# A change to a kernel

A Trainium2 kernel in raw Bass. Each change is traced through the code before it is run; then its result is given, and at the end why.

## The inputs

From the reference program:

~~~python
kernel_name = 'mk_prb_d1_jaxref_r8_5d4ddb'
_drawn_inputs = setup_inputs
def setup_inputs(seed: int=0):
    np.random.seed(seed)
    _w = jnp.asarray
    def _L0_attn_setup():
        import jax, jax.numpy as jnp
        import numpy as np
        B, S, D = (2, 256, 128)
        H, DH = (16, 64)
        SCALE = DH ** (-0.5)
        key = jax.random.key(seed)
        ks = jax.random.split(key, 5)
        def w(k, shape):
            return jax.random.normal(k, shape, dtype=jnp.float32) * 0.02
        return {'x': jax.random.normal(ks[0], (B, S, D), dtype=jnp.float32), 'Wq': w(ks[1], (D, H * DH)), 'Wk': w(ks[2], (D, H * DH)), 'Wv': w(ks[3], (D, H * DH)), 'Wo': w(ks[4], (H * DH, D)), 'bo': jnp.zeros((D,), dtype=jnp.float32)}
    _L0_attn_in = _L0_attn_setup()
    def _L0_ffn_setup():
        import jax, jax.numpy as jnp
        import numpy as np
        B, T, D, E = (4, 128, 128, 8)
        HD = 4 * D
        key = jax.random.key(seed)
        k1, k2, k3, k4 = jax.random.split(key, 4)
        std = 0.5 * D ** (-0.5)
        bound = 3.0 ** 0.5 * std
        x = jax.random.normal(k1, (B, T, D), dtype=jnp.float32)
        router_w = jax.random.normal(k2, (E, D), dtype=jnp.float32) * 0.02
        expert_fc = jax.random.uniform(k3, (E, D, HD), dtype=jnp.float32, minval=-bound, maxval=bound)
        expert_proj = jax.random.normal(k4, (E, D, HD), dtype=jnp.float32) * 0.02
        return {'x': x, 'router_w': router_w, 'expert_fc': expert_fc, 'expert_proj': expert_proj}
    _L0_ffn_in = _L0_ffn_setup()
    _d = {'L0_attn_x': _L0_attn_in['x'], 'L0_attn_Wq': _L0_attn_in['Wq'], 'L0_attn_Wk': _L0_attn_in['Wk'], 'L0_attn_Wv': _L0_attn_in['Wv'], 'L0_attn_Wo': _L0_attn_in['Wo'], 'L0_attn_bo': _L0_attn_in['bo'], 'L0_ffn_router_w': _L0_ffn_in['router_w'], 'L0_ffn_expert_fc': _L0_ffn_in['expert_fc'], 'L0_ffn_expert_proj': _L0_ffn_in['expert_proj']}
    _x0 = _d['L0_attn_x']
    _d['L0_attn_x'] = jax.random.normal(jax.random.fold_in(jax.random.key(seed), 1), (1, 2048, 128), dtype=_x0.dtype)
    del _x0
    return _d
def setup_inputs(seed=0):
    import zlib
    import numpy as np
    out = dict(_drawn_inputs(seed))
    spreads = {'L0_attn_bo': (0.0, 0.316)}
    factors = {'L0_attn_Wq': 8.0, 'L0_attn_Wk': 8.0, 'L0_attn_Wv': 8.0, 'L0_attn_Wo': 8.0}
    for name, (base, spread) in spreads.items():
        noise = np.random.default_rng([zlib.crc32(name.encode()), seed]).standard_normal(out[name].shape)
        drawn = base * np.exp(spread * noise) if base else spread * noise
        out[name] = jnp.asarray(drawn.astype(out[name].dtype))
    for name, factor in factors.items():
        out[name] = (out[name] * factor).astype(out[name].dtype)
    return out
~~~

## The kernel

This version passes the check below. Parts that the changes do not touch are left out, as marked.

~~~python
from contextlib import ExitStack
import numpy as np
import concourse.bass as bass
from concourse import mybir
F32 = mybir.dt.float32
F32R = mybir.dt.float32r
U32 = mybir.dt.uint32
I32 = mybir.dt.int32
ALU = mybir.AluOpType
ACT = mybir.ActivationFunctionType
AX = mybir.AxisListType
S, D, H, DH = 2048, 128, 16, 64
E, HD = 8, 512
P = 128
NT = S // P
QB = 512
JB = S // QB
TB = QB // P
PAIRS = H // 2
NB = PAIRS * JB
NC = HD // P
SCALE = DH ** -0.5
EPS = 1e-5
class Lin:
    def __init__(self, off, coef=0, i=None):
        self.off, self.coef, self.i = off, (coef if i is not None else 0), i
    def __add__(self, k):
        return Lin(self.off + k, self.coef, self.i)
    def __sub__(self, k):
        return self + (-k)
    def __floordiv__(self, k):
        assert self.coef % k == 0
        return Lin(self.off // k, self.coef // k, self.i)
    def __mod__(self, k):
        assert self.coef % k == 0
        return self.off % k
    def place(self, a, r=0):
        v = a * self.off + r
        return v if self.i is None else self.i * (a * self.coef) + v
    def times(self, a, r=0):
        assert self.i is None or a * self.off + r >= 1
        return self.place(a, r)
def wait(eng, sem, value):
    if isinstance(value, int) and value <= 0:
        return
    eng.wait_ge(sem, value)
# ... lines 47 to 49 left out
UNITS = 16
RING = 4
AT_DEN, AT_KV, AT_Q, AT_WO, AT_NM, AT_T = 2, (4, 10), 6, 8, 12, 13
# ... lines 53 to 59 left out
def layer(nc, x, wq, wk, wv, wo, bo, router_wT, fc, projT, out):
    with ExitStack() as ctx:
        def sb(name, shape, dt=F32):
            return ctx.enter_context(nc.sbuf_tensor(name, shape, dt))
        def sem(name):
            return ctx.enter_context(nc.semaphore(name))
        def bank(name, n=1):
            return ctx.enter_context(nc.psum_tensor(name, [P, n * QB], F32))
        Y = sb("Y", [P, NT, D])
        xT, xhi, xlo = sb("xT", [P, S]), sb("xhi", [P, S], F32R), sb("xlo", [P, S], F32R)
        ident, ones = sb("ident", [P, P]), sb("ones", [P, P])
        own = [slice(0, DH), slice(DH, P)]
        other = [slice(DH, P), slice(0, DH)]
        maxrow = [slice(DH, DH + 1), slice(0, 1)]
        K1, K2 = ([[sb(f"{n}_{k}{h}", [P, S], F32R) for h in range(2)] for k in range(2)] for n in ("K1", "K2"))
        Q1, Q2 = ([[sb(f"{n}_{k}{h}", [P, QB], F32R) for h in range(2)] for k in range(JB)] for n in ("Q1", "Q2"))
        V = [sb(f"V{k}", [P, NT, P]) for k in range(2)]
        qhi, qlo, khi, klo = (sb(n, [P, QB], F32R) for n in ("qhi", "qlo", "khi", "klo"))
        wraw = [sb(f"wraw{k}", [P, 3, P]) for k in range(2)]
        whi = [sb(f"whi{k}", [P, 2, P], F32R) for k in range(2)]
        wlo = [sb(f"wlo{k}", [P, 2, P], F32R) for k in range(2)]
        wo_s = [sb(f"wo{k}", [P, D]) for k in range(2)]
# ... lines 82 to 88 stand in the diff
        top, slot = sb("top", [P, NT]), sb("slot", [P, NT], U32)
        tiles_of, end, start_ = (sb(n_, [P, E]) for n_ in ("tiles_of", "end", "start"))
        past, owner, owner_i = sb("past", [P, TILES, E]), sb("owner", [P, TILES]), sb("owner_i", [P, TILES], I32)
        before_p, gate = sb("before_p", [P, P]), sb("gate", [P, E, NT])
        falling, tokens_in, tile_no, one_e = (
            sb(n_, [P, k]) for n_, k in (("falling", E), ("tokens_in", NT), ("tile_no", TILES), ("one_e", E)))
        tok, tokT, w1, w2 = sb("tok", [P, D]), sb("tokT", [P, P]), sb("w1", [P, HD]), sb("w2", [P, NC, D])
        up, hid, res = sb("up", [P, NC * P]), sb("hid", [P, NC * P]), sb("res", [P, D])
        sorted_x = nc.dram_tensor("sorted_x", (TILES * P, D), F32, kind="Internal").ap()
        sorted_y = nc.dram_tensor("sorted_y", (TILES * P, D), F32, kind="Internal").ap()
        osb, rd, on = sb("osb", [P, QB]), sb("rd", [P, QB]), sb("on", [P, QB])
        mx, nm = sb("mx", [P, 2, UNITS]), sb("nm", [P, 2, UNITS // 2])
        mrow = sb("mrow", [UNITS // 2, P], F32R)
        MB = [bank(f"MB{k}", 2) for k in range(2)]
        SB = [bank(f"SB{h}") for h in range(2)]
        OB, XB = bank("OB"), bank("XB")
        t_s, t_m, t_pv, t_q, t_k, t_v, t_den, t_wo, t_nm = (
            sem(f"t_{n}") for n in ("s", "m", "pv", "q", "k", "v", "den", "wo", "nm"))
        a_e, a_o, a_q, a_k, a_w, a_v, a_nm = (sem(f"a_{n}") for n in ("e", "o", "q", "k", "w", "v", "nm"))
        v_m, v_nm, v_q, v_k, v_w, v_a, v_rd, v_y = (
# ... lines 109 to 122 stand in the diff
            g = UNITS + kt + LEAD
            return n + g // UNITS, g % UNITS
        def added(n, kt):
            return n.times(NT - 1, max(kt, 1))
        def kv_jobs(n):
            j = n % JB
            return [("k" if j < 2 else "v", n // JB + 1, 2 * (j % 2) + c) for c in range(2)]
        def schedule(eng, first, block, last):
            first()
            block(Lin(0))
            with eng.Fori(0, TURNS) as i:
                for b in range(1, LOOP + 1):
                    block(Lin(b, LOOP, i))
            for n in range(1 + LOOP * TURNS, NB):
                block(Lin(n))
            last()
        def before(n, limit):
            return n.i is not None or n.off < limit
        def q_ready(eng, m):
# ... lines 142 to 147 stand in the diff
            return a[:, j * TB:(j + 1) * TB, :]
        def over(a, n):
            return a.unsqueeze(2).to_broadcast([P, a.shape[1], n])
        def under(a, n):
            return a.unsqueeze(1).to_broadcast([P, n, a.shape[1]])
        def has_tile(n):
            return n.i is not None or 0 < n.off <= TILES
        with nc.Block() as block:
            @block.sync
            def _(sp):
                def load_w(pair):
                    k, cols = pair % 2, bass.ds(address(sp, pair.place(P)), P)
                    wait(sp, t_v, pair.times(JB, -JB))
                    for n, w in enumerate((wq, wk, wv)):
                        sp.dma_start(wraw[k][:, n, :], w[:, cols]).then_inc(d_w[k], 16)
                def load_wo(pair):
                    rows = bass.ds(address(sp, pair.place(P)), P)
                    if pair.i is not None or pair.off:
                        wait(sp, t_wo, pair.times(JB, 1 - JB))
                    sp.dma_start(wo_s[pair % 2][:, :], wo[rows, :]).then_inc(d_wo[pair % 2], 16)
                def copy(dst, src, s):
                    sp.dma_start(dst.bitcast(F32), src.bitcast(F32)).then_inc(s, 16)
                def spread_q(m):
                    k = m % JB
                    wait(sp, v_q, m.times(1, 1))
                    for h in range(2):
                        copy(Q1[k][h][own[h], :], qhi[own[h], :], d_q[k])
                        copy(Q2[k][h][own[h], :], qhi[own[h], :], d_q[k])
                        copy(Q1[k][h][other[h], :], qlo[own[h], :], d_q[k])
                def spread_k(pair, c):
                    k, q = pair % 2, slice(c * QB, (c + 1) * QB)
                    wait(sp, v_k, pair.times(JB, c + 1))
                    for h in range(2):
# ... lines 181 to 186 stand in the diff
                    wait(sp, g_c, 1)
                    for h in range(2):
                        copy(Q2[k][h][maxrow[h], :], mrow[h * TB:(h + 1) * TB, :], d_nm[k])
                def load_tile(r):
                    e = sp.value_load(owner_i[0:1, bass.ds(r.place(1), 1)], min_val=0, max_val=E - 1)
                    sp.dma_start(tok[:, :], sorted_x[bass.ds(r.place(P), P), :]).then_inc(d_tile, 16)
                    sp.dma_start(w1[:, :], fc[bass.ds(e, 1), :, :].rearrange("e d h -> d (e h)")).then_inc(d_tile, 16)
                    sp.dma_start(w2[:, :, :], projT[bass.ds(e, 1), :, :].rearrange("e (c p) d -> p (e c) d", p=P))\
                      .then_inc(d_tile, 16)
                def store_tile(r):
                    wait(sp, a_res, r.times(1, 1))
                    sp.dma_start(sorted_y[bass.ds(r.place(P), P), :], res[:, :]).then_inc(d_res, 16)
                def first():
                    xv = x.rearrange("o (t p) d -> p (o t) d", p=P)
                    for j in range(JB):
                        sp.dma_start(chunk(Y, j), chunk(xv, j)).then_inc(d_x[j], 16)
# ... lines 203 to 215 stand in the diff
                    pair = n // JB
                    if has_tile(n):
# ... lines 218 to 234 stand in the diff
                        place_max(n + 1)
                def last():
                    ov = out.rearrange("o (t p) d -> p (o t) d", p=P)
                    for j in range(JB):
                        sp.wait_ge(v_y, NB - JB + j + 1)
                        sp.dma_start(ov[:, j * TB:(j + 1) * TB, :], Y[:, j * TB:(j + 1) * TB, :]).then_inc(d_out, 16)
                    sp.wait_ge(d_out, 16 * JB)
                schedule(sp, first, one, last)
            @block.gpsimd
            def _(pool):
                def add(n, kt):
# ... lines 246 to 252 left out
                    pool.tensor_tensor(a[:, :], src[:, :], EX[1][kt % RING][:, :], ALU.add).then_inc(g_a, 1)
                def normalise(n):
                    wait(pool, v_rd, n.times(1, 1))
                    wait(pool, a_o, n.times(1, 1))
                    pool.tensor_tensor(on[:, :], osb[:, :], rd[:, :], ALU.mult).then_inc(g_on, 1)
                def square(r):
                    wait(pool, a_up, r.times(1, 1))
                    pool.tensor_tensor(hid[:, :], up[:, :], up[:, :], ALU.mult).then_inc(g_hid, 1)
                def indexed(k):
                    return bass.IndirectOffsetOnAxis(ap=slot[:, k:k + 1], axis=0)
                def sort_tokens(ks):
                    pool.wait_ge(v_slot, 1)
                    pool.wait_ge(d_res, 16)
                    for k in ks:
                        pool.indirect_dma_start(sorted_x, indexed(k), xn[:, k, :], None).then_inc(d_sort, 16)
                def fetch_results(ks):
                    pool.wait_ge(d_res, 16 * (TILES + 1))
                    pool.wait_ge(t_pv, NT * (NB - JB))
                    for k in ks:
                        pool.indirect_dma_start(V[0][:, k, :], None, sorted_y, indexed(k)).then_inc(d_back, 16)
                def first():
                    pool.memset(res[:, :], 0.0).then_inc(g_i, 1)
                    pool.memset(eps[:, :], EPS).then_inc(g_i, 1)
                    pool.memset(ident[:, :], 0.0).then_inc(g_i, 1)
                    pool.wait_ge(g_i, 3)
                    pool.affine_select(out=ident[:, :], in_=ident[:, :], compare_op=ALU.not_equal, fill=1.0,
                                       base=0, pattern=[[-1, P]], channel_multiplier=1).then_inc(g_i, 1)
                    pool.memset(ones[:, :], 1.0).then_inc(g_i, 1)
                    pool.wait_ge(g_i, 5)
# ... lines 282 to 286 left out
                    for a, n, step, base in ((falling, E, -1, E), (tokens_in, NT, P, 0), (tile_no, TILES, 1, 0)):
                        ins = pool.iota(a[:, :], [[step, n]], base=base, channel_multiplier=0,
                                        allow_small_or_imprecise_dtypes=True)
                    ins.then_inc(g_i, 1)
                    pool.wait_ge(g_i, 6)
                    ins = []
                    for h in range(2):
                        for k in range(2):
                            pool.memset(K2[k][h][other[h], :].bitcast(F32), 0.0)
                        for k in range(JB):
                            ins.append(pool.memset(Q2[k][h][other[h], :].bitcast(F32), 0.0))
                    ins[-1].then_inc(g_c, 1)
                    pool.wait_ge(g_c, 1)
                    for h in range(2):
                        for k in range(2):
                            ins = pool.memset(K2[k][h][maxrow[h], :].bitcast(F32), 1.0)
                    ins.then_inc(g_c, 1)
# ... lines 304 to 310 stand in the diff
                        add(n, kt)
                        if kt == 5 and not (n.i is None and n.off == 0):
                            normalise(n - 1)
                        if kt == AT_UP + 1 and has_tile(n):
                            square(n - 1)
                        if kt >= 8 and n.i is None and n.off == 0:
                            sort_tokens((2 * kt - NT, 2 * kt - NT + 1))
                        if n.i is None and n.off == NB - JB:
                            fetch_results((kt,) if kt > 1 else (0, 1))
                schedule(pool, first, one, lambda: normalise(Lin(NB - 1)))
            @block.scalar
            def _(act):
                def exps(n, kt):
                    for h in range(2):
# ... lines 325 to 329 left out
                        act.activation(EX[h][kt % RING][:, :], SB[h][:, :], ACT.Exp).then_inc(a_e, 1)
                def split_w(pair):
                    k = pair % 2
                    wait(act, d_w[k], (pair // 2).times(48, 48))
                    wait(act, t_q, pair.times(JB, -JB))
                    act.activation(whi[k][:, :, :], wraw[k][:, 0:2, :], ACT.Copy).then_inc(a_w, 1)
                def high_q(m, XB=XB):
                    wait(act, t_q, m.times(1, 1))
                    if before(m, 1) and m.i is None:
                        pass
                    else:
                        q_ready(act, m - 1)
                    act.activation(qhi[:, :], XB[:, :], ACT.Copy, scale=SCALE).then_inc(a_q, 1)
                def kv(kind, pair, c, XB=XB):
                    if kind == "k":
                        wait(act, t_k, pair.times(JB, c + 1))
                        if c:
                            wait(act, d_k[pair % 2], (pair // 2).times(JB * KD, c * KD))
                        elif not (pair.i is None and pair.off == 0):
                            k_ready(act, pair - 1)
                        act.activation(khi[:, :], XB[:, :], ACT.Copy).then_inc(a_k, 1)
                    else:
                        wait(act, t_v, pair.times(JB, c + 1))
                        wait(act, t_pv, pair.times(NT * JB, 1 - NT * JB))
                        act.activation(V[pair % 2][:, c * TB:(c + 1) * TB, :].rearrange("p t d -> p (t d)"), XB[:, :],
                                       ACT.Copy).then_inc(a_v, 1)
                def max_rows(m):
                    wait(act, t_nm, m.times(1, 1))
                    if not (m.i is None and m.off == 0):
                        old = m - 1
                        wait(act, d_nm[old % JB], (old // JB).times(32, 32))
                    act.activation(mrow[:, :], XB[0:UNITS // 2, 0:P], ACT.Copy).then_inc(a_nm, 1)
                def take_o(n):
# ... lines 363 to 381 stand in the diff
                def rectify(r):
                    wait(act, t_up, r.times(1, 1))
                    act.activation(up[:, :], XB[:, :], ACT.Relu).then_inc(a_up, 1)
                def take_result(r):
                    wait(act, t_down, r.times(1, 1))
# ... lines 387 to 401 stand in the diff
                            if kind == "v":
                                kv("v", Lin(0), c)
                            else:
                                high_q(Lin(c))
                    max_rows(Lin(0))
                def one(n):
                    for kt in range(NT):
# ... lines 409 to 416 left out
                        if kt == 0 and not (n.i is None and n.off == 0):
                            take_o(n - 1)
                        if kt == 1 and n % JB == 0 and before(n, NB - JB):
                            split_w(n // JB + 1)
                        if kt in AT_KV and before(n, NB - JB):
                            kv(*kv_jobs(n)[AT_KV.index(kt)])
                        if kt == AT_Q and before(n, NB - 3):
                            high_q(n + 3)
                        if kt == AT_T and before(n, NB - 1):
                            max_rows(n + 1)
# ... lines 427 to 435 stand in the diff
                    dve.tensor_reduce(nm[:, m % 2, :], mx[:, m % 2, :].rearrange("p (a b) -> p a b", b=2), AX.X,
                                      ALU.max, negate=True).then_inc(v_nm, 1)
                def add(n, kt):
                    a = acc[0][n % 2]
                    wait(dve, a_e, n.times(2 * NT, 2 * kt + 1))
                    if kt == 1:
                        src = EX[0][0]
                    else:
                        wait(dve, v_a, n.times(NT - 1, kt - 1))
                        src = a
                    dve.tensor_tensor(a[:, :], src[:, :], EX[0][kt % RING][:, :], ALU.add).then_inc(v_a, 1)
                def low_w(pair):
# ... lines 448 to 472 stand in the diff
                    ins.then_inc(v_r, 1)
                    dve.wait_ge(v_r, routed[0])
                def choose():
                    logit = XB[:, 0:NT * E].rearrange("p (t e) -> p e t", e=E)
                    by_tile = logit.rearrange("p e t -> p t e")
                    dve.wait_ge(t_lg, 1)
                    dve.wait_ge(g_i, 6)
                    step(dve.tensor_reduce(top[:, :], by_tile, AX.X, ALU.max))
                    step(dve.tensor_tensor(pick[:, :, :], logit, under(top[:, :], E), ALU.is_equal))
                    step(dve.tensor_tensor(pick[:, :, :], pick[:, :, :], over(falling[:, :], NT), ALU.mult))
                    step(dve.tensor_reduce(top[:, :], pick[:, :, :].rearrange("p e t -> p t e"), AX.X, ALU.max))
# ... lines 484 to 507 left out
                def take_back(j):
                    dve.wait_ge(d_back, 16 * NT)
                    dve.wait_ge(v_y, NB - JB)
                    dve.tensor_tensor(chunk(Y, j), chunk(Y, j), chunk(V[0], j), ALU.add).then_inc(v_back, 1)
                def low_q(m, XB=XB):
                    wait(dve, a_q, m.times(1, 1))
                    dve.scalar_tensor_tensor(out=qlo[:, :], in0=XB[:, :], scalar=SCALE, in1=qhi[:, :],
                                             op0=ALU.mult, op1=ALU.subtract).then_inc(v_q, 1)
                def low_k(pair, c, XB=XB):
                    wait(dve, a_k, pair.times(JB, c + 1))
                    dve.tensor_tensor(klo[:, :], XB[:, :], khi[:, :], ALU.subtract).then_inc(v_k, 1)
                def invert(n):
                    wait(dve, t_den, n.times(1, 1))
                    dve.reciprocal(rd[:, :], XB[:, :]).then_inc(v_rd, 1)
                def sum_up(n):
                    wait(dve, t_wo, n.times(1, 1))
                    if n.i is None and n.off == NB - JB:
                        dve.wait_ge(v_back, JB)
# ... lines 526 to 545 stand in the diff
                    for u in range(LEAD - 1):
                        maxima(Lin(1), u)
                def one(n):
                    start = n.i is None and n.off == 0
                    for kt in range(NT):
                        m, u = unit(n, kt - 1)
                        if before(m, NB):
                            maxima(m, u)
                        if kt > 1:
                            add(n, kt - 1)
                        if kt == 0 and not start:
                            add(n - 1, NT - 1)
# ... lines 558 to 561 left out
                        if kt in AT_KV and before(n, NB - JB):
                            kind, pair, c = kv_jobs(n)[AT_KV.index(kt)]
# ... lines 564 to 573 left out
                        if kt == AT_WO:
                            if start:
                                dve.wait_ge(g_y, JB)
                            else:
                                sum_up(n - 1)
                        if kt == AT_NM and before(n, NB - 1):
                            minus_max(n + 1)
                def last():
                    add(Lin(NB - 1), NT - 1)
                    invert(Lin(NB - 1))
                    sum_up(Lin(NB - 1))
                schedule(dve, first, one, last)
            @block.tensor
            def _(pe):
                freed = [None]
                def take_spare(sem_, value):
                    if freed[0]:
# ... lines 591 to 601 stand in the diff
                    pe.wait_ge(d_c, 32)
                    for k in range(NT):
                        mm = pe.matmul(XB[:, k * E:(k + 1) * E], xT[:, k * P:(k + 1) * P], rw[:, :], start=True, stop=True)
                    mm.then_inc(t_lg, 1)
                def ranks():
                    take_spare(v_mask, 2)
                    pe.wait_ge(g_i, 6)
# ... lines 609 to 612 left out
                def turn_tokens(r):
                    take_spare(a_tok, r.times(1, 1))
                    wait(pe, d_tile, r.times(48, 48))
                    pe.transpose(XB[:, 0:P], tok[:, :], ident[:, :]).then_inc(t_tok, 1)
                def expert_up(r):
                    take_spare(a_up, r.times(1, 1))
                    wait(pe, a_tok, r.times(1, 1))
                    for c in range(NC):
                        mm = pe.matmul(XB[:, c * P:(c + 1) * P], w1[:, c * P:(c + 1) * P], tokT[:, :], start=True, stop=True)
                    mm.then_inc(t_up, 1)
                def expert_down(r):
                    take_spare(a_res, r.times(1, 1))
                    wait(pe, g_hid, r.times(1, 1))
                    for c in range(NC):
                        mm = pe.matmul(XB[:, 0:D], hid[:, c * P:(c + 1) * P], w2[:, c, :], start=(c == 0), stop=(c == NC - 1))
                    mm.then_inc(t_down, 1)
                def scores(n, kt):
                    par, k, keys = (n // JB) % 2, n % JB, slice(kt * P, (kt + 1) * P)
                    for h in range(2):
                        wait(pe, a_e, n.times(2 * NT, 2 * kt + h - 1))
                        if kt == 0:
                            q_ready(pe, n)
                        pe.matmul(SB[h][:, :], K1[par][h][:, keys], Q1[k][h][:, :], start=True, stop=False)
                        if kt == 0 and h == 0:
# ... lines 637 to 652 stand in the diff
                    wait(pe, a_e, n.times(2 * NT, 2 * kt + 2))
                    if kt == 0:
                        wait(pe, a_o, n.times(1))
                        wait(pe, a_v, (n // JB).times(JB, JB))
                    for h in range(2):
                        mm = pe.matmul(OB[own[h], :], V[(n // JB) % 2][:, kt, own[h]], EX[h][kt % RING][:, :],
                                       start=(kt == 0), stop=(kt == NT - 1))
                    mm.then_inc(t_pv, 1)
                def split_product(w, par, c, XB):
                    q = slice(c * QB, (c + 1) * QB)
                    pe.matmul(XB[:, :], whi[par][:, w, :], xhi[:, q], start=True, stop=False)
                    pe.matmul(XB[:, :], wlo[par][:, w, :], xhi[:, q], start=False, stop=False)
                    return pe.matmul(XB[:, :], whi[par][:, w, :], xlo[:, q], start=False, stop=True)
                def make_q(m, bank=XB):
                    if bank is XB:
                        take_spare(v_q, m.times(1, 1))
                    wait(pe, v_w, (m // JB).times(1, 1))
                    split_product(0, (m // JB) % 2, m % JB, bank).then_inc(t_q, 1)
                def make_kv(kind, pair, c, bank=XB):
                    if kind == "k":
# ... lines 673 to 675 left out
                        split_product(1, pair % 2, c, bank).then_inc(t_k, 1)
                    else:
                        take_spare(a_v, pair.times(JB, c + 1))
                        wait(pe, d_w[pair % 2], (pair // 2).times(48, 48))
                        for k in range(TB):
                            tok = slice((c * TB + k) * P, (c * TB + k + 1) * P)
                            mm = pe.matmul(XB[:, k * P:(k + 1) * P], xT[:, tok], wraw[pair % 2][:, 2, :],
                                           start=True, stop=True)
                        mm.then_inc(t_v, 1)
                def denominators(n):
# ... lines 686 to 688 left out
                    for h in range(2):
                        mm = pe.matmul(XB[own[h], :], ones[:, 0:DH], acc[h][n % 2][:, :], start=True, stop=True)
                    mm.then_inc(t_den, 1)
                def project(n):
# ... lines 693 to 696 left out
                    for q in range(TB):
                        mm = pe.matmul(XB[:, q * P:(q + 1) * P], on[:, q * P:(q + 1) * P], wo_s[pair % 2][:, :],
                                       start=True, stop=True)
                    mm.then_inc(t_wo, 1)
                def turn_max(m):
                    take_spare(a_nm, m.times(1, 1))
                    wait(pe, v_nm, m.times(1, 1))
                    pe.transpose(XB[0:UNITS // 2, 0:P], nm[:, m % 2, :], ident[:, :]).then_inc(t_nm, 1)
                def first():
                    pe.wait_ge(g_i, 4)
                    for j in range(JB + 1):
                        if j < JB:
                            turn_x(j)
# ... lines 710 to 719 stand in the diff
                                make_kv("v", Lin(0), c)
                            else:
                                make_q(Lin(c))
                    turn_max(Lin(0))
                    for u in range(LEAD):
                        max_unit(Lin(1), u)
                def one(n):
                    start = n.i is None and n.off == 0
                    if n.i is not None and n.off == 1:
# ... lines 729 to 770 left out
def kernel(L0_attn_x, L0_attn_Wq, L0_attn_Wk, L0_attn_Wv, L0_attn_Wo, L0_attn_bo, L0_ffn_router_w, L0_ffn_expert_fc,
# ... lines 772 to 775 left out
    ins = {
# ... lines 777 to 780 left out
    ins = {n: np.ascontiguousarray(a) for n, a in ins.items()}
# ... lines 782 to 786 left out
~~~

## The check

Each version is built for the chip and then run in the instruction-level simulator with its race detector on. The run must end, and the outputs must be finite and agree with the reference within bounds. A version can fail by a data race, a semaphore race, a deadlock, NaN or inf, wrong values, a read of memory that it has not written, or a refusal by the build. The simulator fills memory that was never written with NaN and refuses most reads of bytes that still belong to an earlier tile.

## Change 1, to the kernel above

~~~diff
--- before.py
+++ after.py
@@ -82,7 +82,8 @@
         EX = [[sb(f"ex{h}{k}", [P, QB]) for k in range(RING)] for h in range(2)]
         acc = [[sb(f"acc{h}{k}", [P, QB]) for k in range(2)] for h in range(2)]
         xn = V[1]
-        mean, var, std, rstd = (sb(n_, [P, NT]) for n_ in ("mean", "var", "std", "rstd"))
+        total_x, minus_mean, var, std, rstd, shift = (
+            sb(n_, [P, NT]) for n_ in ("total_x", "minus_mean", "var", "std", "rstd", "shift"))
         bob, eps = sb("bob", [P, D]), sb("eps", [P, 1])
         rw = sb("rw", [P, E])
         pick, mask, total, cum, place = (sb(n_, [P, E, NT]) for n_ in ("pick", "mask", "total", "cum", "place"))
@@ -109,14 +110,16 @@
             sem(f"v_{n}") for n in ("m", "nm", "q", "k", "w", "a", "rd", "y"))
         g_a, g_on, g_c = sem("g_a"), sem("g_on"), sem("g_c")
         d_x, d_c = [sem(f"d_x{j}") for j in range(JB)], sem("d_c")
-        v_ln, v_xc, v_xn, a_sq, a_std, t_x, a_x, a_hi, v_lo, g_y, g_i = (
-            sem(n_) for n_ in ("v_ln", "v_xc", "v_xn", "a_sq", "a_std", "t_x", "a_x", "a_hi", "v_lo", "g_y", "g_i"))
+        v_ln, v_mean, v_rs, v_sh, a_xn, a_sq, a_std, t_x, a_x, v_lo, g_y, g_i = (sem(n_) for n_ in (
+            "v_ln", "v_mean", "v_rs", "v_sh", "a_xn", "a_sq", "a_std", "t_x", "a_x", "v_lo", "g_y", "g_i"))
+        a_q0 = sem("a_q0")
         d_zero, t_lg, t_rk, v_r, v_mask, v_slot, v_own, d_sort = (
             sem(n_) for n_ in ("d_zero", "t_lg", "t_rk", "v_r", "v_mask", "v_slot", "v_own", "d_sort"))
         d_tile, t_tok, t_up, t_down, a_tok, a_up, a_res, g_hid, d_res, d_back, v_back = (
             sem(n_) for n_ in ("d_tile", "t_tok", "t_up", "t_down", "a_tok", "a_up", "a_res", "g_hid", "d_res", "d_back", "v_back"))
         d_q, d_nm = ([sem(f"d_{n}{k}") for k in range(JB)] for n in ("q", "nm"))
         d_k, d_w, d_wo = ([sem(f"d_{n}{k}") for k in range(2)] for n in ("k", "w", "wo"))
+        d_k0 = [sem(f"d_k0{c}") for c in range(JB)]
         d_out = sem("d_out")
         QD, KD = 6 * 16, 6 * 16
         def unit(n, kt):
@@ -142,6 +145,8 @@
             wait(eng, d_q[m % JB], (m // JB).times(QD, QD))
         BETWEEN = {1: ("v", 0), 3: ("v", 1), 5: ("v", 2), 7: ("v", 3), 9: ("q", 1), 12: ("q", 2)}
         START = [SB[0], SB[1], OB, XB]
+        TX = [MB[j % 2][:, j // 2 * QB:(j // 2 + 1) * QB] for j in range(JB)]
+        ORDER = list(range(0, UNITS, 2)) + list(range(1, UNITS, 2))
         def k_ready(eng, pair):
             wait(eng, d_k[pair % 2], (pair // 2).times(JB * KD, JB * KD))
         def chunk(a, j):
@@ -181,6 +186,17 @@
                         copy(K1[k][h][own[h], q], khi[own[h], :], d_k[k])
                         copy(K1[k][h][other[h], q], khi[own[h], :], d_k[k])
                         copy(K2[k][h][own[h], q], klo[own[h], :], d_k[k])
+                def spread_k0(c):
+                    q = slice(c * QB, (c + 1) * QB)
+                    sp.wait_ge(a_k, c + 1)
+                    for h in range(2):
+                        copy(K1[0][h][other[h], q], K1[0][h][own[h], q], d_k0[c])
+                def spread_q0():
+                    sp.wait_ge(v_q, 1)
+                    for h in range(2):
+                        copy(Q1[0][h][other[h], :], qlo[own[h], :], d_q[0])
+                    sp.wait_ge(a_q0, 1)
+                    sp.sem_inc(d_q[0], QD - 32)
                 def place_max(m):
                     k = m % JB
                     wait(sp, a_nm, m.times(1, 1))
@@ -203,13 +219,19 @@
                     load_w(Lin(0))
                     sp.dma_start(rw[:, :], router_wT).then_inc(d_c, 16)
                     sp.dma_start(bob[:, :], bo.rearrange("(o d) -> o d", o=1).to_broadcast([P, D])).then_inc(d_c, 16)
+                    for c in range(JB):
+                        spread_k0(c)
+                        if c == 0:
+                            spread_q0()
                     load_w(Lin(1))
                     load_wo(Lin(0))
                     sp.wait_ge(g_i, 1)
                     sp.dma_start(sorted_x.rearrange("(r p) d -> p r d", p=P), under(res[:, :], TILES)).then_inc(d_res, 16)
                     for c in range(JB):
-                        spread_k(Lin(0), c)
-                    for m in range(3):
+                        sp.wait_ge(d_k0[c], 32)
+                    sp.wait_ge(v_k, JB)
+                    sp.sem_inc(d_k[0], JB * KD)
+                    for m in (1, 2):
                         spread_q(Lin(m))
                     place_max(Lin(0))
                 def one(n):
@@ -218,17 +240,18 @@
                         sp.wait_ge(d_sort, 16 * NT)
                         sp.wait_ge(v_own, 1)
                         load_tile(n - 1)
-                    if before(n, NB - JB):
-                        for kind, p, c in kv_jobs(n):
-                            if kind == "k":
-                                spread_k(p, c)
                     if n % JB == 1:
                         if before(n, NB - 2 * JB):
                             load_w(pair + 2)
+                        if before(n, NB - JB):
+                            load_wo(pair + 1)
+                    spread = kv_jobs(n) if before(n, NB - JB) and n % JB < 2 else [None, None]
+                    if spread[0]:
+                        spread_k(*spread[0][1:])
                     if before(n, NB - 3):
                         spread_q(n + 3)
-                    if n % JB == 1 and before(n, NB - JB):
-                        load_wo(pair + 1)
+                    if spread[1]:
+                        spread_k(*spread[1][1:])
                     if has_tile(n):
                         store_tile(n - 1)
                     if before(n, NB - 1):
@@ -304,7 +327,7 @@
                     pool.wait_ge(g_c, 2)
                     pool.wait_ge(d_c, 32)
                     for j in range(JB):
-                        pool.wait_ge(v_xc, j + 1)
+                        pool.wait_ge(a_xn, j + 1)
                         pool.tensor_tensor(chunk(Y, j), chunk(Y, j), under(bob[:, :], TB), ALU.add).then_inc(g_y, 1)
                 def one(n):
                     for kt in range(1, NT):
@@ -363,19 +386,39 @@
                     wait(act, t_pv, n.times(NT, NT))
                     act.activation(osb[:, :], OB[:, :], ACT.Copy).then_inc(a_o, 1)
                 def root(j):
-                    act.wait_ge(v_xc, j + 1)
-                    act.wait_ge(g_i, 2)
+                    act.wait_ge(v_mean, j + 1)
                     for k in range(j * TB, (j + 1) * TB):
-                        ins = act.activation(EX[1][j][:, k % TB * D:(k % TB + 1) * D], xn[:, k, :], ACT.Square, accum_out=var[:, k:k + 1])
+                        ins = act.activation(EX[1][j][:, k % TB * D:(k % TB + 1) * D], Y[:, k, :], ACT.Square,
+                                             bias=minus_mean[:, k:k + 1], accum_out=var[:, k:k + 1])
                     ins.then_inc(a_sq, 1)
                     act.wait_ge(a_sq, j + 1)
                     c = slice(j * TB, (j + 1) * TB)
                     act.activation(std[:, c], var[:, c], ACT.Sqrt, bias=eps[:, 0:1], scale=1.0 / D).then_inc(a_std, 1)
+                def rows(j):
+                    act.wait_ge(v_sh, j + 1)
+                    for k in range(j * TB, (j + 1) * TB):
+                        ins = act.activation(xn[:, k, :], Y[:, k, :], ACT.Identity, bias=shift[:, k:k + 1],
+                                             scale=rstd[:, k:k + 1])
+                    ins.then_inc(a_xn, 1)
                 def turned(j):
                     q = slice(j * QB, (j + 1) * QB)
                     act.wait_ge(t_x, j + 1)
-                    act.activation(xhi[:, q], MB[j % 2][:, 0:QB], ACT.Copy).then_inc(a_hi, 1)
-                    act.activation(xT[:, q], MB[j % 2][:, 0:QB], ACT.Copy).then_inc(a_x, 1)
+                    act.activation(xhi[:, q], TX[j], ACT.Copy)
+                    act.activation(xT[:, q], TX[j], ACT.Copy).then_inc(a_x, 1)
+                def high_k0(c):
+                    act.wait_ge(t_k, c + 1)
+                    for h in range(2):
+                        ins = act.activation(K1[0][h][own[h], c * QB:(c + 1) * QB], START[c][own[h], :], ACT.Copy)
+                    ins.then_inc(a_k, 1)
+                def high_q0():
+                    act.wait_ge(t_q, 1)
+                    for h in range(2):
+                        ins = act.activation(Q1[0][h][own[h], :], SB[0][own[h], :], ACT.Copy, scale=SCALE)
+                    ins.then_inc(a_q, 1)
+                    act.wait_ge(a_q, 1)
+                    for h in range(2):
+                        ins = act.activation(Q2[0][h][own[h], :], Q1[0][h][own[h], :], ACT.Copy)
+                    ins.then_inc(a_q0, 1)
                 def copy_tokens(r):
                     wait(act, t_tok, r.times(1, 1))
                     act.activation(tokT[:, :], XB[:, 0:P], ACT.Copy).then_inc(a_tok, 1)
@@ -387,15 +430,21 @@
                     wait(act, d_res, r.times(16, 16))
                     act.activation(res[:, :], XB[:, 0:D], ACT.Copy).then_inc(a_res, 1)
                 def first():
-                    split_w(Lin(0))
-                    for j in range(JB + 2):
-                        if j < JB:
-                            root(j)
-                        if 1 <= j <= JB:
-                            turned(j - 1)
-                        if j >= 2:
-                            kv("k", Lin(0), j - 2, START[j - 2])
-                    high_q(Lin(0), SB[0])
+                    act.wait_ge(g_i, 2)
+                    act.activation(std[:, 0:1], eps[:, 0:1], ACT.Sqrt)
+                    for s_ in range(JB + 3):
+                        if s_ < JB:
+                            root(s_)
+                        if s_ == 1:
+                            split_w(Lin(0))
+                        if 1 <= s_ < JB + 1:
+                            rows(s_ - 1)
+                        if 2 <= s_ < JB + 2:
+                            turned(s_ - 2)
+                        if s_ >= 3:
+                            high_k0(s_ - 3)
+                            if s_ == 3:
+                                high_q0()
                     for u in range(UNITS):
                         if u in BETWEEN:
                             kind, c = BETWEEN[u]
@@ -427,9 +476,10 @@
                 schedule(act, first, one, lambda: take_o(Lin(NB - 1)))
             @block.vector
             def _(dve):
-                def maxima(m, u):
-                    wait(dve, t_m, m.times(UNITS, u + 1))
-                    dve.tensor_reduce(mx[:, m % 2, u:u + 1], MB[u % 2][:, :], AX.X, ALU.max).then_inc(v_m, 1)
+                def maxima(m, i, u=None):
+                    u = i if u is None else u
+                    wait(dve, t_m, m.times(UNITS, i + 1))
+                    dve.tensor_reduce(mx[:, m % 2, u:u + 1], MB[i % 2][:, :], AX.X, ALU.max).then_inc(v_m, 1)
                 def minus_max(m):
                     wait(dve, v_m, m.times(UNITS, UNITS))
                     wait(dve, t_nm, m.times(1, -1))
@@ -448,25 +498,34 @@
                     k = pair % 2
                     wait(dve, a_w, pair.times(1, 1))
                     dve.tensor_tensor(wlo[k][:, :, :], wraw[k][:, 0:2, :], whi[k][:, :, :], ALU.subtract).then_inc(v_w, 1)
-                def centre(j):
+                def means(j):
                     c = slice(j * TB, (j + 1) * TB)
                     dve.wait_ge(d_x[j], 16)
-                    dve.tensor_reduce(mean[:, c], chunk(Y, j), AX.X, ALU.add).then_inc(v_ln, 1)
-                    dve.wait_ge(v_ln, 2 * j + 1)
-                    dve.tensor_scalar(mean[:, c], mean[:, c], 1.0 / D, None, ALU.mult).then_inc(v_ln, 1)
-                    dve.wait_ge(v_ln, 2 * j + 2)
-                    dve.tensor_tensor(chunk(xn, j), chunk(Y, j), over(mean[:, c], D), ALU.subtract).then_inc(v_xc, 1)
-                def scale(j):
+                    dve.tensor_reduce(total_x[:, c], chunk(Y, j), AX.X, ALU.add).then_inc(v_ln, 1)
+                    dve.wait_ge(v_ln, j + 1)
+                    dve.tensor_scalar(minus_mean[:, c], total_x[:, c], -1.0 / D, None, ALU.mult).then_inc(v_mean, 1)
+                def scales(j):
                     c = slice(j * TB, (j + 1) * TB)
                     dve.wait_ge(a_std, j + 1)
-                    dve.reciprocal(rstd[:, c], std[:, c]).then_inc(v_xn, 1)
-                    dve.wait_ge(v_xn, 2 * j + 1)
-                    dve.tensor_tensor(chunk(xn, j), chunk(xn, j), over(rstd[:, c], D), ALU.mult).then_inc(v_xn, 1)
+                    dve.reciprocal(rstd[:, c], std[:, c]).then_inc(v_rs, 1)
+                    dve.wait_ge(v_rs, j + 1)
+                    dve.tensor_tensor(shift[:, c], minus_mean[:, c], rstd[:, c], ALU.mult).then_inc(v_sh, 1)
                 def low_x(j):
                     q = slice(j * QB, (j + 1) * QB)
-                    dve.wait_ge(a_hi, j + 1)
                     dve.wait_ge(a_x, j + 1)
                     dve.tensor_tensor(xlo[:, q], xT[:, q], xhi[:, q], ALU.subtract).then_inc(v_lo, 1)
+                def low_k0(c):
+                    q = slice(c * QB, (c + 1) * QB)
+                    dve.wait_ge(a_k, c + 1)
+                    for h in range(2):
+                        ins = dve.tensor_tensor(K2[0][h][own[h], q], START[c][own[h], :], K1[0][h][own[h], q], ALU.subtract)
+                    ins.then_inc(v_k, 1)
+                def low_q0():
+                    dve.wait_ge(a_q, 1)
+                    for h in range(2):
+                        ins = dve.scalar_tensor_tensor(out=qlo[own[h], :], in0=SB[0][own[h], :], scalar=SCALE,
+                                                       in1=Q1[0][h][own[h], :], op0=ALU.mult, op1=ALU.subtract)
+                    ins.then_inc(v_q, 1)
                 routed = [0]
                 def step(ins):
                     routed[0] += 1
@@ -526,20 +585,23 @@
                     y = Y[:, (n % JB) * TB:(n % JB + 1) * TB, :].rearrange("p t d -> p (t d)")
                     dve.tensor_tensor(y, XB[:, :], y, ALU.add).then_inc(v_y, 1)
                 def first():
-                    for j in range(JB + 3):
-                        if j < JB:
-                            centre(j)
-                        if 1 <= j <= JB:
-                            scale(j - 1)
-                        if j == 1:
+                    means(0)
+                    means(1)
+                    for s_ in range(1, JB + 3):
+                        if s_ < JB + 1:
+                            scales(s_ - 1)
+                        if s_ < JB - 1:
+                            means(s_ + 1)
+                        if s_ == 1:
                             low_w(Lin(0))
-                        if 2 <= j <= JB + 1:
-                            low_x(j - 2)
-                        if j >= 3:
-                            low_k(Lin(0), j - 3, START[j - 3])
-                    low_q(Lin(0), SB[0])
+                        if 2 <= s_ < JB + 2:
+                            low_x(s_ - 2)
+                        if s_ >= 3:
+                            low_k0(s_ - 3)
+                        if s_ == 3:
+                            low_q0()
                     for u in range(UNITS):
-                        maxima(Lin(0), u)
+                        maxima(Lin(0), u, ORDER[u])
                         if u in BETWEEN and BETWEEN[u][0] == "q":
                             low_q(Lin(BETWEEN[u][1]))
                     minus_max(Lin(0))
@@ -591,11 +653,9 @@
                         wait(pe, *freed[0])
                     freed[0] = (sem_, value)
                 def turn_x(j):
-                    pe.wait_ge(v_xn, 2 * j + 2)
-                    if j >= 2:
-                        pe.wait_ge(a_x, j - 1)
+                    pe.wait_ge(a_xn, j + 1)
                     for k in range(TB):
-                        mm = pe.transpose(MB[j % 2][:, k * P:(k + 1) * P], xn[:, j * TB + k, :], ident[:, :])
+                        mm = pe.transpose(TX[j][:, k * P:(k + 1) * P], xn[:, j * TB + k, :], ident[:, :])
                     mm.then_inc(t_x, 1)
                 def logits():
                     take_spare(v_mask, 1)
@@ -637,16 +697,18 @@
                             wait(pe, d_nm[k], (n // JB).times(32, 32))
                             wait(pe, g_c, 2)
                         pe.matmul(SB[h][:, :], K2[par][h][:, keys], Q2[k][h][:, :], start=False, stop=True).then_inc(t_s, 1)
-                def max_unit(m, u):
+                def max_unit(m, i, u=None):
+                    u = i if u is None else u
                     h, q, half = u // 8, u % 8 // 2, u % 2
                     par, k = (m // JB) % 2, m % JB
-                    wait(pe, v_m, m.times(UNITS, u - 1))
-                    if u == 0:
+                    wait(pe, v_m, m.times(UNITS, i - 1))
+                    if i == 0:
                         q_ready(pe, m)
-                        k_ready(pe, m // JB)
+                        if m.i is not None or m.off:
+                            k_ready(pe, m // JB)
                     for c in range(2):
                         keys = slice((2 * half + c) * QB, (2 * half + c + 1) * QB)
-                        mm = pe.matmul(MB[u % 2][:, c * QB:(c + 1) * QB], Q1[k][h][:, q * P:(q + 1) * P],
+                        mm = pe.matmul(MB[i % 2][:, c * QB:(c + 1) * QB], Q1[k][h][:, q * P:(q + 1) * P],
                                        K1[par][h][:, keys], start=True, stop=True)
                     mm.then_inc(t_m, 1)
                 def times_v(n, kt):
@@ -710,10 +772,15 @@
                         if j:
                             pe.wait_ge(v_lo, j)
                             make_kv("k", Lin(0), j - 1, START[j - 1])
-                    pe.wait_ge(v_k, 1)
-                    make_q(Lin(0), SB[0])
+                        if j == 2:
+                            pe.wait_ge(v_k, 1)
+                            make_q(Lin(0), SB[0])
+                    pe.wait_ge(a_x, JB)
                     for u in range(UNITS):
-                        max_unit(Lin(0), u)
+                        if u in (0, UNITS // 2):
+                            for c in (0, 1) if u == 0 else (2, 3):
+                                pe.wait_ge(d_k0[c], 32)
+                        max_unit(Lin(0), u, ORDER[u])
                         if u in BETWEEN:
                             kind, c = BETWEEN[u]
                             if kind == "v":
~~~

### Trace

1. Hunks, in diff order.
   - `mean` is replaced by `total_x`, `minus_mean`, `shift`.
   - Semaphores `v_xc`, `v_xn`, `a_hi` go. `v_mean`, `v_rs`, `v_sh`, `a_xn`, `a_q0`, `d_k0[4]` come.
   - `TX` gives four PSUM regions in MB, and `ORDER` reorders the first 16 max units.
   - SP: `spread_k0`, `spread_q0`, and `sem_inc` on `d_q[0]` and `d_k[0]`. The block body is reordered.
   - Pool: the bias add waits on `a_xn`.
   - Act: `root`, `rows`, `turned`, `high_k0`, `high_q0`, a new `first`.
   - DVE: `maxima`, `means`, `scales`, `low_k0`, `low_q0`, a new `first`.
   - PE: `turn_x`, `max_unit`, `make_q(Lin(0))` moved to j == 2, and a wait on `a_x`.

2. Space. In bytes per partition:
   - Y 8192, xT/xhi/xlo 24576, ident/ones 1024, K 65536, Q 32768, V 16384, qhi..klo 8192.
   - wraw 3072, whi/wlo 4096, wo 1024, EX 16384, acc 8192. Running sum 189440.
   - bob/eps/rw 548, five [E,NT] tiles 2560, six norm tiles 384, top/slot 128, the three E tiles 96.
   - TILES is not printed; `fetch_results` at n = 28 suggests at most 28. With 23: past 736, owners 184.
   - before_p/gate 1024, iota tiles 220, tok/tokT 1024, w1/w2 4096, up/hid 4096, res 512, osb/rd/on 6144, mx/nm 192, mrow 512.
   - The total is 211896 against about 212,800. TILES = 28 adds 220, and it still fits. Growth is 128 bytes.

3. Layer norm values. `minus_mean` = -total/D, and Square with that bias sums (Y-mean)^2 into `var`. `std` = sqrt(var/D+eps). `shift` = -mean*rstd, and Identity gives rstd*Y+shift, the same value as before up to rounding. Could a router choice flip? Only when two logits lie within about 1e-7; the logit spread is about 0.2 over 2048 tokens, so this is improbable.

4. Norm ordering.
   - `means(j)` waits `d_x[j]`, then `v_ln >= j+1`, one increment per call, so the count fits. Act waits `v_mean`, which follows the landing of Y.
   - `scales` reads `minus_mean` on the engine that wrote it. Its `a_std >= j+1` comes after act's `v_mean` wait, so that write is complete.
   - `rows` waits `v_sh`, behind `v_rs`.
   - Pool overwrites Y after `a_xn >= j+1`, later than both act reads and the DVE reduction.
   - The warm-up Sqrt writes `std[:,0:1]` after `g_i >= 2`. The real write follows `a_sq >= 1`, raised by a later act instruction; the ScalarE queue is strict FIFO.

5. Start-up deadlock?
   - Act: root0; root1, split_w, rows0; root2, rows1, turned0; root3, rows2, turned1, high_k0(0), high_q0; rows3, turned2, high_k0(1); turned3, high_k0(2); high_k0(3).
   - DVE: means0, means1; scales0, means2, low_w; scales1, means3, low_x0; scales2, low_x1, low_k0(0), low_q0; scales3, low_x2, low_k0(1); low_x3, low_k0(2); low_k0(3).
   - root3 needs means3, which precedes low_x0. high_k0(0) needs `t_k` 1, hence turn_x(1) from rows1 and low_x0 from turned0; both are earlier.
   - high_q0 needs `make_q` on PE, after turn_x(2) (rows2), `v_lo >= 2` (turned1, low_x1) and `v_k >= 1` (high_k0(0), low_k0(0)). All precede it.
   - rows3 needs scales3, behind low_q0, whose `a_q` 1 has come. turn_x(3) follows, then low_x3 releases k3. No cycle.

6. PSUM.
   - `TX[0..3]` are MB0 bank 0, MB1 bank 0, MB0 bank 1, MB1 bank 1: four distinct banks, so dropping turn_x's old `a_x` wait is harmless. The first max unit stands behind `pe.wait_ge(a_x, JB)`.
   - `START[c]`: act reads after `t_k`, DVE after `a_k >= c+1`, so the two never meet in a bank. SB[0] is rewritten by `make_q` after `v_k >= 1`, then act and DVE read it in turn through `a_q`.
   - Are SB[1] and OB free for block 0? PE passes `k_ready` in `max_unit(Lin(1), 0)`; that value follows SP's `v_k >= 4`.

7. `turned` no longer signals after xhi. The increment sits on the later xT copy in the same FIFO engine, so `a_x` covers both, as the final `ins` does in `high_k0`.

8. Pair 0 operands. The old path gave K1 own = khi, K1 other = khi, K2 own = klo. Now act writes K1 own, the DMA copies own to other, and DVE writes K2 own as PSUM minus K1. The halves use equal start partitions. Q1 own is scaled hi, Q1 other is qlo by DMA, and Q2 own is copied from Q1 after `act.wait_ge(a_q, 1)`. Pool's zeros and the max rows touch only `other`, so they are disjoint. Nothing is left unwritten.

9. Counts.
   - `d_q[0]`: 16+16+(96-32) = 96, reached only when both DMAs have landed and `a_q0` is met. No subset reaches 96. The next spread into slot 0 is m = 4, held by `v_q >= 5`.
   - `d_k[0]`: one increment of 4*96 = 384, after all `d_k0[c] >= 32` and `v_k >= 4`. `k_ready(pair 0)` asks 384, and pair 2 asks 384+c*96, matching.
   - act's `high_q(Lin(1))` waits `d_q[0]` 96, which guards qlo against the DMA. SP issues `spread_q0` right after `spread_k0(0)`, before anything dependent on that wait.

10. Max units. `ORDER` is 0,2,..,14,1,..,15. Even u has half = 0, keys in chunks 0 and 1, waited at index 0. Odd u uses chunks 2 and 3, waited at index 8. PE and DVE both pick `MB[i % 2]`, and `v_m >= i-1` with `t_m >= i+1` count by position. Each u column of mx is written once. PE skips `k_ready` for m = 0 only, so SP's late 384 cannot block it. m = 1 is waited in full.

11. SP block reorder. At n = 1, `load_wo(1)` waits `t_wo >= 1`, project(0) in block 1 near kt 8, now ahead of spreading chunk 2.
   - Does PE need chunk 2 before then? Act's kt 4 job c = 2 needs `d_k >= 2*96`, spread in block 0. Its kt 6 `high_q(4)` needs `d_q[3]`, also from block 0. Only kt 10, c = 3, needs chunk 2. Project precedes it.
   - Middle trip n = 13: `t_wo >= 13`, project(12), same place. Last n = 25: `t_wo >= 25`, same.
   - `load_w(pair+2)` keeps `t_v >= 4(pair+1)`, met in the prior pair's blocks, which covers all wraw readers through PE order.
   - The second `spread_k` waits a kt 10 result, before `place_max` at kt 13, so the chain still runs forward. PE lines around the project call are left out; AT_WO = 8 gives its position.

12. Weighing. The riskiest new access is PE reading K1[0] and Q1[0], half written by act and half by DMA. It is closed by `pe.wait_ge(d_k0[c], 32)` and the 96 on `d_q[0]` that includes SP's increment after `a_q0`. Residual risk lies in unseen uses of removed names and in how the builder takes `sem_inc` of 384, on which the Trainium skill does not say. The forecast is a pass.

Verdict before the run: it passes the check (chance of passing: 84 in 100).

### Result

The version passed the check.

## Why change 1 passed

A near version failed with a data race:

~~~text
PsumBankConflict: PSUM bank conflict (core 0): DVE READ(MB0) and the earlier Activation READ(MB0) both use PSUM bank 0, partitions 0-31, and nothing orders them: the earlier instruction is Activation instruction #27 and engine DVE is only synchronized with Activation instructions through #26.
Prior Instruction I-2153 : ACT Activation out=[dt.float32@xT_set:[[2048, 128], [1, 512]]] in=[dt.float32@MB0_set:[[1024, 128], [1, 512]], 0, 1, 0] func=ActivationFunctionType.Copy  update:S[a_x]++1
[cut]
~~~

From that version to this one (the hunks that bear on the fault; 4 others are left out):

~~~diff
--- before.py
+++ after.py
@@ -111,6 +111,6 @@
         g_a, g_on, g_c = sem("g_a"), sem("g_on"), sem("g_c")
         d_x, d_c = [sem(f"d_x{j}") for j in range(JB)], sem("d_c")
-        v_ln, v_mean, v_rs, v_sh, a_xn, a_sq, a_std, t_x, a_x, a_hi, v_lo, g_y, g_i = (sem(n_) for n_ in (
-            "v_ln", "v_mean", "v_rs", "v_sh", "a_xn", "a_sq", "a_std", "t_x", "a_x", "a_hi", "v_lo", "g_y", "g_i"))
+        v_ln, v_mean, v_rs, v_sh, a_xn, a_sq, a_std, t_x, a_x, v_lo, g_y, g_i = (sem(n_) for n_ in (
+            "v_ln", "v_mean", "v_rs", "v_sh", "a_xn", "a_sq", "a_std", "t_x", "a_x", "v_lo", "g_y", "g_i"))
         a_q0 = sem("a_q0")
         d_zero, t_lg, t_rk, v_r, v_mask, v_slot, v_own, d_sort = (
@@ -401,5 +404,5 @@
                     q = slice(j * QB, (j + 1) * QB)
                     act.wait_ge(t_x, j + 1)
-                    act.activation(xhi[:, q], TX[j], ACT.Copy).then_inc(a_hi, 1)
+                    act.activation(xhi[:, q], TX[j], ACT.Copy)
                     act.activation(xT[:, q], TX[j], ACT.Copy).then_inc(a_x, 1)
                 def high_k0(c):
@@ -410,8 +413,11 @@
                 def high_q0():
                     act.wait_ge(t_q, 1)
-                    for q, s_ in ((Q1, a_q), (Q2, a_q0)):
-                        for h in range(2):
-                            ins = act.activation(q[0][h][own[h], :], SB[0][own[h], :], ACT.Copy, scale=SCALE)
-                        ins.then_inc(s_, 1)
+                    for h in range(2):
+                        ins = act.activation(Q1[0][h][own[h], :], SB[0][own[h], :], ACT.Copy, scale=SCALE)
+                    ins.then_inc(a_q, 1)
+                    act.wait_ge(a_q, 1)
+                    for h in range(2):
+                        ins = act.activation(Q2[0][h][own[h], :], Q1[0][h][own[h], :], ACT.Copy)
+                    ins.then_inc(a_q0, 1)
                 def copy_tokens(r):
                     wait(act, t_tok, r.times(1, 1))
@@ -507,6 +513,6 @@
                 def low_x(j):
                     q = slice(j * QB, (j + 1) * QB)
-                    dve.wait_ge(a_hi, j + 1)
-                    dve.tensor_tensor(xlo[:, q], TX[j], xhi[:, q], ALU.subtract).then_inc(v_lo, 1)
+                    dve.wait_ge(a_x, j + 1)
+                    dve.tensor_tensor(xlo[:, q], xT[:, q], xhi[:, q], ALU.subtract).then_inc(v_lo, 1)
                 def low_k0(c):
                     q = slice(c * QB, (c + 1) * QB)
~~~

The start-up shares PSUM banks between two readers, and that is where it could most easily have broken. In `turned(j)`, ScalarE reads `TX[j]` twice, for `xhi` and then `xT`; only the `xT` copy carries `a_x`. In `low_x`, VectorE waits `dve.wait_ge(a_x, j + 1)` and reads `xT` and `xhi` from SBUF, so MB has no VectorE reader here.

The near version signalled `a_hi` on the `xhi` copy, and `low_x` then read `TX[j]`. The message names ACT I-2153, the `xT` copy out of MB0 (#27), with VectorE ordered only through #26, likely the `xhi` copy. The VectorE read is likely `low_x`. The Trainium skill's PSUM page states the rule: two engines may not access one bank in one quadrant together, reads against reads included. Message and page agree.

The same shape stood in `high_q0`. There the `Q2` copies read `SB[0]` after `a_q` had released `low_q0` onto that bank. Now `Q2` copies `Q1[0][h][own[h], :]` after `act.wait_ge(a_q, 1)`, which leaves `SB[0]` to VectorE. That pair was not run by itself. In the kernel before the change, `low_x` already waited `a_x` and read `xT`, and the first `Q2` was filled by SP's DMA.

On a chip. No chip run of this version is shown, and a pass in the simulator leaves that open.

The trace in hindsight. The forecast was right. Recounted: 96 on `d_q[0]`, 4*96 = 384 on `d_k[0]`, and `t_wo` 1, 13 and 25 all agree with the code.

Step 6 shows that `TX` uses four banks and that `START` readers take turns. Step 7 covers `a_x`, and step 8 the `Q2` source. The trace never says that `low_x` reads SBUF instead of `TX[j]`, the point that separates the near version.

Step 11 rests on left-out lines around the project call, step 2 on an assumed TILES. In this simulator the pass settles the doubts over `sem_inc` of 384 and over unseen uses of removed names.

To carry over. When a reader of a PSUM bank is released by a semaphore, list every later access that the signalling engine still makes to that bank and quadrant, reads included. Check that the increment sits on the last of them, that those behind it are ordered after the released reader by waits, or that the released reader takes its data from SBUF.
